# A change to a kernel

A Trainium2 kernel in raw Bass. Each change is traced through the code before it is run; then its result is given, and at the end why.

## The inputs

From the reference program:

~~~python
kernel_name = 'mk_adaln_attn_ffn_d1_seqx_r4_aaa5e3'
~~~

The reference program's inputs, by name, type and shape:

~~~text
x: float32 [64, 64, 256]
cond_64: float32 [64, 64]
fside_16xSxS_0: float32 [16, 64, 64]
mask_BxS_bk0: bool [64, 64]
L0_cond_wt: float32 [8, 256]
L0_cond_wg: float32 [8, 64]
L0_cond_w_gate: float32 [8, 256, 128]
L0_cond_w_up: float32 [8, 256, 128]
L0_cond_w_down: float32 [8, 128, 256]
L0_cond_sw_gate: float32 [256, 256]
L0_cond_sw_up: float32 [256, 256]
L0_cond_sw_down: float32 [256, 256]
L0_attn_Wq: float32 [256, 256]
L0_attn_Wk: float32 [256, 256]
L0_attn_Wv: float32 [256, 256]
L0_attn_Wo: float32 [256, 256]
L0_attn_rel_emb: float32 [32, 16]
L0_cond2_g_in: float32 [256]
L0_cond2_null_attn_bias: float32 [16]
L0_cond2_Wq: float32 [256, 1024]
L0_cond2_Wkv: float32 [256, 128]
L0_cond2_Wo: float32 [1024, 256]
L0_cond2_g_out: float32 [256]
L0_ffn_router_w: float32 [64, 256]
L0_ffn_correction_bias: float32 [64]
L0_ffn_up_w: float32 [64, 256, 128]
L0_ffn_down_w: float32 [64, 128, 256]
L0_ffn_shared_up_w: float32 [256, 512]
L0_ffn_shared_down_w: float32 [512, 256]
~~~

## The kernel

This version passes the check below. Parts that the changes do not touch are left out, as marked.

~~~python
import math
from contextlib import ExitStack
import numpy as np
import concourse.bass as bass
from concourse import mybir
F32 = mybir.dt.float32
U8 = mybir.dt.uint8
ALU = mybir.AluOpType
ACT = mybir.ActivationFunctionType
AX = mybir.AxisListType
P = 128
SEQS, S, D = 64, 64, 256
T = SEQS * S
NT = T // P
BT = 512
NB = T // BT
TPB = BT // P
SPB = BT // S
C = D // P
# ... lines 20 to 24 left out
H1, DK1 = 16, 16
H2, DH2 = 16, 64
J2 = H2 // 2
KN = S + 1
# ... lines 29 to 36 left out
GB = 4
# ... lines 38 to 44 left out
def bucket_runs():
# ... lines 46 to 51 left out
    runs, at = [], 0
    for i in range(1, REL + 1):
        if i == REL or bucket[i] != bucket[at]:
            runs.append((at, i, int(bucket[at])))
            at = i
    return runs
class Steps:
    def __init__(self, eng, sem, turn=0, per=0, start=0):
        self.eng, self.sem, self.per, self.k = eng, sem, per, 0
        self.base = turn * per + start if per else start
    def done(self, ins):
        self.k += 1
        ins.then_inc(self.sem, 1)
        self.eng.wait_ge(self.sem, self.base + self.k)
    def close(self):
        assert self.k == self.per, (self.k, self.per)
def wait(eng, sem, value):
    if not (isinstance(value, int) and value <= 0):
        eng.wait_ge(sem, value)
def turns(eng, n, body):
# ... lines 72 to 77 stand in the diff
    ctx = ExitStack()
    with ctx:
        def sb(name, shape, dt=F32):
            return ctx.enter_context(nc.sbuf_tensor(name, shape, dt))
        def sem(name):
            return ctx.enter_context(nc.semaphore(name))
        rel_rows = nc.dram_tensor("rel_rows", (S, H1, REL), F32).ap()
        x_slots = nc.dram_tensor("x_slots", (NBLK * P, ROW), F32).ap()
        y_rows = nc.dram_tensor("y_rows", (T * K2 + P, D), F32).ap()
        block_expert = nc.dram_tensor("block_expert", (3 * P,), I32).ap()
        ctx.enter_context(nc.allow_non_contiguous_dma(reason="a few columns of constants"))
        ps = ctx.enter_context(nc.psum_tensor("ps", [P, 8, 512], F32))
        wide = sb("wide", [P, E2 * D])
        feat = wide[:, 0:C * T].rearrange("p (c t) -> p c t", c=C)
        acc = sb("acc", [P, NT, D])
        att = wide[:, C * T:].rearrange("p (t d) -> p t d", d=D)
        ident = sb("ident", [P, P])
        comb1 = sb("comb1", [P, NT, N1])
        mv1 = sb("mv1", [P, NT, 2])
        rstd = sb("rstd", [P, NT])
        def make_identity(pool, seen, done):
            pool.memset(ident[:], 0.0).then_inc(seen, 1)
            pool.wait_ge(seen, 1)
            pool.affine_select(out=ident[:], in_=ident[:], compare_op=ALU.not_equal, fill=1.0, base=0,
                               pattern=[[-1, P]], channel_multiplier=1).then_inc(done, 1)
        def router1():
            ph = ExitStack()
            with ph:
                def sb(name, shape, dt=F32):
                    return ph.enter_context(nc.sbuf_tensor(name, shape, dt))
                def sem(name):
                    return ctx.enter_context(nc.semaphore("r1_" + name))
# ... lines 110 to 120 left out
                shifted, expd, dve_step = sem("shifted"), sem("expd"), sem("dve_step")
# ... lines 122 to 191 left out
        def experts(tag, n_exp, comb, comb_at, in_ws, down_w, gated):
# ... lines 193 to 195 left out
            PER = 2 * NB
            with ph:
                def sb(name, shape, dt=F32):
                    return ph.enter_context(nc.sbuf_tensor(tag + name, shape, dt))
                def sem(name):
                    return ctx.enter_context(nc.semaphore(tag + name))
                w_in = sb("w_in", [P, 2, n_in, C, P])
# ... lines 203 to 282 left out
                def _(dve):
                    def accumulate(n, turn, first):
                        w, b = n // NB, n % NB
                        if b == 0:
                            dve.tensor_copy(cexp[:, w, :], comb[:, :, bass.ds(turn * 2 + w + comb_at, 1)].rearrange(
                                "p t o -> p (t o)")).then_inc(c_ready, 1)
                            dve.wait_ge(c_ready, turn * 2 + w + 1)
                        dve.wait_ge(y_ps, turn * PER + n + 1)
                        for t in range(TPB):
                            tile = b * TPB + t
                            last = dve.scalar_tensor_tensor(acc[:, tile, :], y_bank(n, t), cexp[:, w, tile:tile + 1],
                                                            acc[:, tile, :], ALU.mult, ALU.add)
                        last.then_inc(y_used, 1)
                    def gate(n, turn, first):
                        dve.wait_ge(r_ready, turn * PER + n + 1)
                        if not (first and n < 2):
                            dve.wait_ge(y_ps, turn * PER + n - 1)
                        dve.tensor_tensor(r[:, n % 2, :], z_bank(0, n), r[:, n % 2, :], ALU.max).then_inc(leaky, 1)
                        dve.wait_ge(leaky, turn * PER + n + 1)
                        dve.tensor_tensor(h[:, n % 2, :], r[:, n % 2, :], z_bank(1, n), ALU.mult).then_inc(h_ready, 1)
                    def turn_body(turn, first=False, final=False):
                        for n in range(PER):
                            if gated:
                                if n + 1 < PER or not final:
# ... lines 307 to 311 left out
                    if TURNS > 2:
                        with dve.Fori(1, TURNS - 1) as turn:
                            turn_body(turn)
                    turn_body(TURNS - 1, final=True)
        def attention1():
            ph = ExitStack()
            with ph:
                def sb(name, shape, dt=F32):
                    return ph.enter_context(nc.sbuf_tensor("a1_" + name, shape, dt))
                def sem(name):
                    return ctx.enter_context(nc.semaphore("a1_" + name))
                wq, wk, wv, wo = (sb(n, [P, C, D]) for n in ("wq", "wk", "wv", "wo"))
                rel = sb("rel", [H1, BUCKETS])
                reld = sb("reld", [H1, REL])
# ... lines 326 to 332 stand in the diff
                kbd = sb("kbd", [P, 2, C, 2, 8, S])
                vbd = sb("vbd", [P, TPB, 8, 2, 2, DK1])
# ... lines 335 to 348 stand in the diff
                kbd_ready, s_ps, s_sh, e_ready, rs_ready = (
                    sem(n) for n in ("kbd_ready", "s_ps", "s_sh", "e_ready", "rs_ready"))
                pT_ps, pT_sb, o_ps, at_sb, aT_ps, aT_sb, yo_ps, tile_done, dve_step = (
                    sem(n) for n in ("pT_ps", "pT_sb", "o_ps", "at_sb", "aT_ps", "aT_sb", "yo_ps", "tile_done",
                                     "dve_step"))
                block = ph.enter_context(nc.Block())
                runs = bucket_runs()
                @block.sync
                def _(sp):
                    for dst, src in ((wq, wqT), (wk, wkT), (wv, wvT), (wo, woT)):
                        sp.dma_start(dst[:], src.rearrange("(c p) n -> p c n", p=P)).then_inc(w_in, 16)
                    sp.dma_start(rel[:], relT).then_inc(rel_in, 16)
                    sp.wait_ge(rel_sb, len(runs))
                    sp.dma_start(rel_rows.rearrange("q h r -> h q r"),
                                 reld[:].unsqueeze(1).to_broadcast([H1, S, REL])).then_inc(rel_out, 16)
                    sp.wait_ge(rel_out, 16)
                    for s in range(2):
# ... lines 366 to 378 stand in the diff
                    pool.wait_ge(own_step, 1)
                    pool.affine_select(out=own[:], in_=own[:], compare_op=ALU.is_ge, fill=0.0, base=0,
                                       pattern=[[-DK1, 8]], channel_multiplier=1).then_inc(own_step, 1)
                    pool.wait_ge(own_step, 2)
                    pool.affine_select(out=own[:], in_=own[:], compare_op=ALU.is_ge, fill=0.0, base=DK1 - 1,
# ... lines 384 to 409 stand in the diff
                                                 qT[:, c, t * P + s * S:t * P + (s + 1) * S],
# ... lines 411 to 491 stand in the diff
                    for lo, hi, bucket in runs:
                        dve.tensor_copy(reld[:, lo:hi], rel[:, bucket:bucket + 1].to_broadcast([H1, hi - lo])
# ... lines 494 to 556 stand in the diff
                tmp = ph.enter_context(nc.sbuf_tensor(tag + "tmp", [P, NT], F32))
                added = ctx.enter_context(nc.semaphore(tag + "added"))
                rooted = ctx.enter_context(nc.semaphore(tag + "rooted"))
                block = ph.enter_context(nc.Block())
                @block.vector
                def _(dve):
                    dve.tensor_scalar(tmp[:], mv1[:, :, 1], EPS, None, ALU.add).then_inc(added, 1)
                    dve.wait_ge(rooted, 1)
                    dve.reciprocal(rstd[:], tmp[:])
                @block.scalar
                def _(act):
                    act.wait_ge(added, 1)
                    act.activation(tmp[:], tmp[:], ACT.Sqrt).then_inc(rooted, 1)
        def attention2():
            ph = ExitStack()
            with ph:
                def sb(name, shape, dt=F32):
                    return ph.enter_context(nc.sbuf_tensor("a2_" + name, shape, dt))
                def sem(name):
                    return ctx.enter_context(nc.semaphore("a2_" + name))
                wq = sb("wq", [P, C, H2 * DH2])
                wkv = sb("wkv", [P, C, 2 * DH2])
                wkk = sb("wkk", [P, C, 2, DH2])
                wo = sb("wo", [P, J2, D])
                gin = sb("gin", [P, C])
                bias = sb("bias", [P, 2, J2, KN])
# ... lines 583 to 585 left out
                xb = sb("xb", [P, TPB, D])
# ... lines 587 to 590 left out
                sc = sb("sc", [P, 2, 2, 4, KN])
                mx = sb("mx", [P, 2, 8])
                rs = sb("rs", [P, 2, 8])
                pT = sb("pT", [KN, 2, 2, 4, P])
                oT = sb("oT", [P, J2, P])
                bst = sb("bst", [P, 6])
                mv = sb("mv", [P, 2])
# ... lines 598 to 600 left out
                w_in, small_in, bias_in, mask_in, bias2_in = (
                    sem(n) for n in ("w_in", "small_in", "bias_in", "mask_in", "bias2_in"))
                causal, madd_ready, kk_ready, null_ready = (
                    sem(n) for n in ("causal", "madd_ready", "kk_ready", "null_ready"))
                xb_ready, xT_ps, xT_act, xT_dve, q_ps, q_act, q_dve = (
                    sem(n) for n in ("xb_ready", "xT_ps", "xT_act", "xT_dve", "q_ps", "q_act", "q_dve"))
                kv_ps, k_sb, v_sb, bm_ready, s_ps, s_sh, s_add, e_ready, r_ready, p_ready = (
                    sem(n) for n in ("kv_ps", "k_sb", "v_sb", "bm_ready", "s_ps", "s_sh", "s_add", "e_ready",
                                     "r_ready", "p_ready"))
                pT_ps, pT_sb, o_ps, oT_sb, yo_ps, tile_done, dve_step = (
# ... lines 611 to 621 stand in the diff
                    sp.dma_start(wkv[:], wkv2.rearrange("(c p) n -> p c n", p=P)).then_inc(w_in, 16)
                    sp.dma_start(wo[:], wo2.rearrange("(j p) n -> p j n", p=P)).then_inc(w_in, 16)
                    sp.dma_start(gin[:], g_in).then_inc(small_in, 16)
                    for h in range(2):
                        sp.dma_start(bias[0:S, h, :, 0:S],
                                     bias2.rearrange("(j h) q k -> h q j k", h=2)[h]).then_inc(bias_in, 16)
                    for s in range(2):
                        for h in range(2):
                            sp.dma_start(bias[s * S:(s + 1) * S, h, :, S:KN],
                                         nbias.rearrange("(j h) -> h j", h=2)[h:h + 1].unsqueeze(2)
                                         .to_broadcast([S, J2, 1])).then_inc(bias2_in, 16)
                    for s in range(2):
                        sp.dma_start(mask8[s * S:(s + 1) * S],
                                     mask.rearrange("(t s) k -> s t k", s=2)[s:s + 1]
                                     .to_broadcast([S, NT, S])).then_inc(mask_in, 16)
                    for h in range(2):
                        sp.dma_start(k[h * DH2:(h + 1) * DH2, :, S:KN],
                                     cond[0, :].rearrange("(d o) -> d o", o=1).unsqueeze(1)
                                     .to_broadcast([DH2, SPB, 1])).then_inc(null_ready, 16)
                    sp.dma_start(v[S:KN, :, :], cond[1:2, :].unsqueeze(1).to_broadcast([1, SPB, DH2])
                                 ).then_inc(null_ready, 16)
                    sp.wait_ge(pad_ready, 1)
                    for i in range(NBLK // 8):
                        sp.dma_start(x_slots[i * 8 * P:(i + 1) * 8 * P, :].rearrange("(b p) d -> p b d", p=P),
                                     pad[:].unsqueeze(1).to_broadcast([P, 8, ROW])).then_inc(padded, 16)
                    sp.wait_ge(padded, NBLK // 8 * 16)
                @block.gpsimd
                def _(pool):
# ... lines 650 to 653 left out
                    pool.wait_ge(bias_in, 32)
                    for h in range(2):
                        pool.affine_select(out=bias[0:S, h, :, 0:S], in_=bias[0:S, h, :, 0:S], compare_op=ALU.is_ge,
# ... lines 657 to 661 left out
                    def bias_mask(n, w):
                        wait(pool, s_add, 2 * (n - 1))
                        pool.tensor_tensor(bm[:, w].rearrange("p h j k -> p (h j) k"),
                                           bias[:].rearrange("p h j k -> p (h j) k"),
# ... lines 666 to 685 left out
                def _(pe):
                    Q_BANK = (2, 3, 6, 7, 4, 5, 6, 7)
                    def scores(b, i):
# ... lines 689 to 704 left out
                    def transpose_x(b):
                        pe.wait_ge(xb_ready, b + 1)
                        wait(pe, s_add, b * HB - 1)
                        for c in range(C):
                            for t in range(TPB):
                                last = pe.transpose(ps[:, 2 + c, t * P:(t + 1) * P], xb[:, t, c * P:(c + 1) * P],
                                                    ident[:])
                        last.then_inc(xT_ps, 1)
# ... lines 713 to 738 left out
                    def transpose_p(b, i):
                        m, g = b * HB + i, i % 2
                        pe.wait_ge(p_ready, m + 1)
                        wait(pe, pT_sb, m)
                        for h in range(2):
                            for jj in range(4):
                                last = pe.transpose(ps[0:KN, 6 + h, jj * P:(jj + 1) * P], sc[:, g, h, jj, :], ident[:])
                        last.then_inc(pT_ps, 1)
                    def outputs(b, i):
# ... lines 748 to 758 left out
                    def project(b, t):
                        n = b * TPB + t
                        pe.wait_ge(oT_sb, 2 * n + 2)
                        wait(pe, tile_done, n)
                        for j in range(J2):
                            last = pe.matmul(ps[:, 1, 0:D], oT[:, j, :], wo[:, j, :],
                                             start=(j == 0), stop=(j == J2 - 1))
                        last.then_inc(yo_ps, 1)
# ... lines 767 to 774 left out
                    def body(b, final):
# ... lines 776 to 796 left out
                def _(act):
# ... lines 798 to 805 left out
                    def features_0(b):
                        act.wait_ge(xT_ps, b + 1)
                        act.activation(xT_[:, 0, :], ps[:, 2, :], ACT.Copy, scale=gin[:, 0:1]).then_inc(xT_act, 1)
# ... lines 809 to 815 left out
                    def exponential(b, i):
                        act.wait_ge(s_sh, b * HB + i + 1)
                        act.activation(sc[:, i % 2], sc[:, i % 2], ACT.Exp).then_inc(e_ready, 1)
# ... lines 819 to 827 left out
                    def body(b, final):
                        for i in range(HB):
                            transposed(b, i)
                            if i + 1 < HB:
                                exponential(b, i + 1)
                            if i + 2 == HB and not final:
                                features_0(b + 1)
                        if not final:
                            keys_and_queries(b + 1)
                            exponential(b + 1, 0)
                    blocks(act, body)
                @block.vector
                def _(dve):
# ... lines 841 to 845 left out
                    PER, AHEAD = TPB * 6, 2
# ... lines 847 to 854 left out
                    def features_1(b):
                        dve.wait_ge(xT_ps, b + 1)
                        dve.tensor_scalar(xT_[:, 1, :], ps[:, 3, :], gin[:, 1:2], None, ALU.mult).then_inc(xT_dve, 1)
# ... lines 858 to 867 left out
                    def shift(b, i, st):
# ... lines 869 to 880 left out
                    def row_sums(b, i, st):
                        g = i % 2
                        dve.wait_ge(e_ready, b * HB + i + 1)
                        st.done(dve.tensor_reduce(rs[:, g], sc[:, g].rearrange("p h j k -> p (h j) k"), AX.X, ALU.add))
                        dve.reciprocal(rs[:, g], rs[:, g]).then_inc(r_ready, 1)
                    def output(b, i):
                        g = i % 2
                        dve.wait_ge(o_ps, b * HB + i + 1)
                        wait(dve, yo_ps, b * TPB + i // 2)
                        dve.tensor_copy(oT[:, 4 * g:4 * g + 4, :].rearrange("p j q -> p (j q)"), ps[:, 0, :]
                                        ).then_inc(oT_sb, 1)
                    def projected(b, t, st):
                        n = b * TPB + t
                        dve.wait_ge(yo_ps, n + 1)
                        dve.tensor_copy(att[:, bass.ds(n, 1), :].rearrange("p o d -> p (o d)"), ps[:, 1, 0:D])
                        st.done(dve.bn_stats(bst[:], ps[:, 1, 0:D]))
                        dve.nop(nofuse=True)
                        st.done(dve.bn_aggr(mv[:], bst[:]))
                        dve.nop(nofuse=True)
                        dve.tensor_copy(mv1[:, bass.ds(n, 1), :].rearrange("p o d -> p (o d)"), mv[:]
                                        ).then_inc(tile_done, 1)
# ... lines 902 to 907 left out
                    def body(b, final):
# ... lines 909 to 931 left out
        def route():
            ph = ExitStack()
            with ph:
                def sb(name, shape, dt=F32):
                    return ph.enter_context(nc.sbuf_tensor("rt_" + name, shape, dt))
                def sem(name):
                    return ctx.enter_context(nc.semaphore("rt_" + name))
# ... lines 939 to 941 left out
                before = sb("before", [P, P])
# ... lines 943 to 957 left out
                sel = sb("sel", [P, TPB, E2])
# ... lines 959 to 988 left out
                lT_ps, lT_sb, l_ps, e_ready, sel_ready, rank_ps, rank_read, init = (
                    sem(n) for n in ("lT_ps", "lT_sb", "l_ps", "e_ready", "sel_ready", "rank_ps", "rank_read", "init"))
                sz_ps, r_ready, h_ready, sy_ps, sy_done, z_staged, w_staged, tables, tables_out, dve_step = (
# ... lines 992 to 1010 left out
                def _(pool):
# ... lines 1012 to 1021 left out
                    def body(b):
# ... lines 1023 to 1038 left out
                def _(pe):
                    pe.wait_ge(small_in, FILLS * 16)
                    pe.wait_ge(made, 5)
                    def body(b):
# ... lines 1043 to 1081 left out
                def _(act):
                    def body(b):
# ... lines 1084 to 1091 left out
                        act.activation(score[:], ps[:, 3, :].rearrange("p (t e) -> p t e", t=TPB)[:, :, 0:E2], ACT.Exp,
                                       scale=-1.0).then_inc(e_ready, 1)
# ... lines 1094 to 1107 left out
                def _(dve):
# ... lines 1109 to 1117 left out
                    PER = 47
                    def body(b):
# ... lines 1120 to 1232 left out
        def slot_experts():
            ph = ExitStack()
            with ph:
                def sb(name, shape, dt=F32):
                    return ph.enter_context(nc.sbuf_tensor("se_" + name, shape, dt))
                def sem(name):
                    return ctx.enter_context(nc.semaphore("se_" + name))
# ... lines 1240 to 1245 left out
                hT = sb("hT", [P, 2, GB, P])
# ... lines 1247 to 1253 left out
                t_ps, t_act, t_dve, z_ps, r_ready, h_ready, hT_ps, hT_sb, y_ps, y_act, y_dve = (
# ... lines 1255 to 1269 left out
                def _(sp):
                    sp.dma_start(be_row[:], block_expert.rearrange("(o n) -> o n", o=1)).then_inc(be_in, 16)
                    xv = x_slots.rearrange("(g b p) d -> g p b d", p=P, b=GB)
# ... lines 1273 to 1350 left out
                def _(act):
                    def turn(n, w, q, live):
# ... lines 1353 to 1366 left out
                        if live(3):
# ... lines 1368 to 1370 left out
                            for b in range(2):
                                last = act.activation(ys[:, (w - 3) % 2, b, :], ps[:, 4, b * D:(b + 1) * D], ACT.Copy,
                                                      scale=tail[:, (w - 3) % XR, b, 1:2])
# ... lines 1374 to 1405 left out
        def combine():
            ph = ExitStack()
            with ph:
                def sb(name, shape, dt=F32):
                    return ph.enter_context(nc.sbuf_tensor("cb_" + name, shape, dt))
                def sem(name):
                    return ctx.enter_context(nc.semaphore("cb_" + name))
# ... lines 1413 to 1417 left out
                summed, added, stored = sem("summed"), sem("added"), [sem("stored0"), sem("stored1")]
# ... lines 1419 to 1422 left out
                def _(sp):
                    def body(q):
                        for w in range(RING):
                            n = q * RING + w
                            wait(sp, summed, n - RING + 1)
                            sp.dma_start(got[:, w], yv[bass.ds(n, 1)].rearrange("o p k d -> p (o k) d")
                                         ).then_inc(here[w], 16)
                    turns(sp, NT // RING, body)
                @block.vector
                def _(dve):
                    def body(q):
# ... lines 1434 to 1447 left out
                def _(act):
                    def body(q):
                        for w in range(2):
                            act.wait_ge(added, q * 2 + w + 1)
                            act.dma_start(ov[bass.ds(q * 2 + w, 1)].rearrange("o p d -> p (o d)"), total[:, w, :]
                                          ).then_inc(stored[w], 16)
# ... lines 1454 to 1528 left out
~~~

## The check

Each version is built for the chip and then run in the instruction-level simulator with its race detector on. The run must end, and the outputs must be finite and agree with the reference within bounds. A version can fail by a data race, a semaphore race, a deadlock, NaN or inf, wrong values, a read of memory that it has not written, or a refusal by the build. The simulator fills memory that was never written with NaN and refuses most reads of bytes that still belong to an earlier tile. The race detector takes semaphore waits and drains, with what follows from them, as order. Queue order serves between TensorE's matmuls and transposes, except in the row-tile case below; on another engine it does not order a compute instruction's write after an earlier compute instruction's read, whatever the distance. It also counts as data races, when nothing orders them, two engines on one PSUM bank and 32-partition quadrant, reads included; two matmuls from different row tiles of one tiling mode into one bank and quadrant; and two Pool instructions in which different Q7 cores both read or both write the same 16 partitions, the cores being counted from each operand's start partition. A wait on an engine's compute instruction covers its earlier compute instructions. Most reads of SBUF or PSUM bytes last written under another tensor's name are refused, padding included.

## Change 1, to the kernel above

~~~diff
--- before.py
+++ after.py
@@ -72,6 +72,11 @@
     body(0)
     with eng.Fori(1, n) as i:
         body(i)
+def blocks(eng, body):
+    body(0, False)
+    with eng.Fori(1, NB - 1) as b:
+        body(b, False)
+    body(NB - 1, True)
 def build(nc, x, xT, condT, cond, bias2, mask, w1gate, w1up, w1down, wtT, wgT,
           wqT, wkT, wvT, woT, relT, g_in, nbias, wq2, wkv2, wo2, rwT, cbias, up2, down2,
           up2s, down2s, g_row, out):
@@ -326,7 +331,8 @@
                 bias = sb("bias", [P, H1, S])
                 own = sb("own", [P, 8])
                 xb = sb("xb", [P, TPB, D])
-                xres = sb("xres", [P, 2, TPB, D])
+                xres = sb("xres", [P, TPB, D])
+                xo = sb("xo", [P, 2, D])
                 hT = sb("hT", [P, C, BT])
                 qT = sb("qT", [P, C, BT])
                 kT = sb("kT", [P, C, BT])
@@ -335,14 +341,14 @@
                 sc = sb("sc", [P, 2, H1, S])
                 mx = sb("mx", [P, 2, H1])
                 rs = sb("rs", [P, 2, H1])
-                pT = sb("pT", [P, 8, P])
+                pT = sb("pT", [P, 2, 8, P])
                 at = sb("at", [P, D])
                 atT = sb("atT", [P, C, P])
                 bst = sb("bst", [P, 6])
                 mv = sb("mv", [P, 2])
                 w_in, rel_in, rel_sb, rel_out, bias_in, res_in = (
-                    sem(n) for n in ("w_in", "rel_in", "rel_sb", "rel_out", "bias_in", "res_in0"))
-                res_sem = [res_in, sem("res_in1")]
+                    sem(n) for n in ("w_in", "rel_in", "rel_sb", "rel_out", "bias_in", "res_in"))
+                s_add, added, kept = sem("s_add"), sem("added"), sem("kept")
                 own_step, own_ready, v_zero = sem("own_step"), sem("own_ready"), sem("v_zero")
                 xb_ready, hT_ps, hT_act, hT_dve = sem("xb_ready"), sem("hT_ps"), sem("hT_act"), sem("hT_dve")
                 qk_ps, qT_sb, kT_sb, v_ps, v_sb = sem("qk_ps"), sem("qT_sb"), sem("kT_sb"), sem("v_ps"), sem("v_sb")
@@ -366,13 +372,10 @@
                         diag = bass.AP(rel_rows.tensor, S - 1, [[H1 * REL - 1, S], [REL, H1], [1, S]])
                         sp.dma_start(bias[s * S:(s + 1) * S], diag).then_inc(bias_in, 16)
                     xv = x.rearrange("(t p) d -> p t d", p=P)
-                    for b in range(2):
-                        sp.dma_start(xres[:, b], xv[:, b * TPB:(b + 1) * TPB, :]).then_inc(res_sem[b], 16)
-                    with sp.Fori(0, NB // 2 - 1) as i:
-                        for w in range(2):
-                            sp.wait_ge(tile_done, (i * 2 + w + 1) * TPB)
-                            sp.dma_start(xres[:, w], xv[:, bass.ds((i * 2 + 2 + w) * TPB, TPB), :]
-                                         ).then_inc(res_sem[w], 16)
+                    def residual(b):
+                        wait(sp, added, b * TPB)
+                        sp.dma_start(xres[:], xv[:, bass.ds(b * TPB, TPB), :]).then_inc(res_in, 16)
+                    turns(sp, NB, residual)
                 @block.gpsimd
                 def _(pool):
                     pool.memset(own[:], 1.0).then_inc(own_step, 1)
@@ -384,26 +387,34 @@
                                        pattern=[[DK1, 8]], channel_multiplier=-1).then_inc(own_ready, 1)
                     pool.wait_ge(own_ready, 1)
                     pool.memset(vbd[:], 0.0).then_inc(v_zero, 1)
-                    with pool.Fori(0, NB) as b:
-                        pool.wait_ge(hT_ps, b)
+                    def hidden(b):
+                        wait(pool, hT_ps, b)
                         pool.tensor_copy(xb[:], acc[:, bass.ds(b * TPB, TPB), :]).then_inc(xb_ready, 1)
+                    def keys_apart(b, t):
                         pool.wait_ge(kT_sb, b * C + C)
-                        for t in range(TPB):
-                            if t < 2:
-                                pool.wait_ge(s_ps, b * TPB)
-                            else:
-                                pool.wait_ge(s_ps, b * TPB + t - 1)
-                            for c in range(C):
-                                kk = kT[:, c, t * P:(t + 1) * P].rearrange("p (s k) -> p s k", s=2)
-                                pool.tensor_tensor(kbd[:, t % 2, c], kk.unsqueeze(2).to_broadcast([P, 2, 8, S]),
-                                                   own[:].unsqueeze(1).unsqueeze(3).to_broadcast([P, 2, 8, S]),
-                                                   ALU.mult).then_inc(kbd_ready, 1)
+                        wait(pool, s_ps, b * TPB + t - 1)
+                        for c in range(C):
+                            kk = kT[:, c, t * P:(t + 1) * P].rearrange("p (s k) -> p s k", s=2)
+                            pool.tensor_tensor(kbd[:, t % 2, c], kk.unsqueeze(2).to_broadcast([P, 2, 8, S]),
+                                               own[:].unsqueeze(1).unsqueeze(3).to_broadcast([P, 2, 8, S]),
+                                               ALU.mult).then_inc(kbd_ready, 1)
+                    def body(b, final):
+                        for t in range(TPB):
+                            keys_apart(b, t)
+                            if t == 1 and not final:
+                                hidden(b + 1)
+                    hidden(0)
+                    blocks(pool, body)
                 @block.tensor
                 def _(pe):
                     def scores(b, t):
-                        pe.wait_ge(kbd_ready, (b * TPB + t + 1) * C)
+                        n = b * TPB + t
+                        pe.wait_ge(kbd_ready, (n + 1) * C)
                         if t >= 2:
-                            pe.wait_ge(s_sh, b * TPB + t - 1)
+                            pe.wait_ge(s_add, n - 1)
+                        else:
+                            pe.wait_ge(qT_sb, b * C + C)
+                            pe.wait_ge(kT_sb, b * C + C)
                         for c in range(C):
                             for s in range(2):
                                 last = pe.matmul(ps[s * S:(s + 1) * S, 2 + 2 * (t % 2) + c, :],
@@ -411,81 +422,152 @@
                                                  kbd[:, t % 2, c, s].rearrange("p h k -> p (h k)"),
                                                  start=True, stop=True)
                         last.then_inc(s_ps, 1)
-                    pe.wait_ge(w_in, 64)
-                    with pe.Fori(0, NB) as b:
+                    def transpose_x(b):
                         pe.wait_ge(xb_ready, b + 1)
-                        pe.wait_ge(tile_done, b * TPB)
+                        wait(pe, s_add, b * TPB - 1)
                         for c in range(C):
                             for t in range(TPB):
-                                last = pe.transpose(ps[:, c, t * P:(t + 1) * P], xb[:, t, c * P:(c + 1) * P], ident[:])
+                                last = pe.transpose(ps[:, 2 + c, t * P:(t + 1) * P], xb[:, t, c * P:(c + 1) * P],
+                                                    ident[:])
                         last.then_inc(hT_ps, 1)
+                    def queries_keys(b):
                         pe.wait_ge(hT_act, b + 1)
                         pe.wait_ge(hT_dve, b + 1)
-                        for i, w in enumerate((wq, wk)):
+                        wait(pe, s_add, b * TPB)
+                        for w, bank in ((wq, 4), (wk, 2)):
                             for m in range(C):
                                 for c in range(C):
-                                    last = pe.matmul(ps[:, 2 + 2 * i + m, :], w[:, c, m * P:(m + 1) * P], hT[:, c, :],
+                                    last = pe.matmul(ps[:, bank + m, :], w[:, c, m * P:(m + 1) * P], hT[:, c, :],
                                                      start=(c == 0), stop=(c == C - 1))
                                 last.then_inc(qk_ps, 1)
+                    def values(b):
+                        wait(pe, pT_sb, b * TPB)
                         for t in range(TPB):
                             for c in range(C):
-                                last = pe.matmul(ps[:, t // 2, (t % 2) * D:(t % 2 + 1) * D],
+                                last = pe.matmul(ps[:, 6 + t // 2, (t % 2) * D:(t % 2 + 1) * D],
                                                  hT[:, c, t * P:(t + 1) * P], wv[:, c, :],
                                                  start=(c == 0), stop=(c == C - 1))
                         last.then_inc(v_ps, 1)
-                        pe.wait_ge(qT_sb, b * C + C)
-                        pe.wait_ge(kT_sb, b * C + C)
-                        scores(b, 0)
-                        for t in range(TPB):
-                            n = b * TPB + t
-                            if t + 1 < TPB:
-                                scores(b, t + 1)
-                            pe.wait_ge(e_ready, n + 1)
+                    def transpose_p(b, t):
+                        n = b * TPB + t
+                        pe.wait_ge(e_ready, n + 1)
+                        if t == 0:
+                            pe.wait_ge(v_sb, b * 4 + 4)
+                        else:
                             pe.wait_ge(pT_sb, n)
-                            for j in range(8):
-                                last = pe.transpose(ps[:, 6 + j // 4, (j % 4) * P:(j % 4 + 1) * P],
-                                                    sc[:, t % 2, 2 * j:2 * j + 2, :].rearrange("p h k -> p (h k)"),
-                                                    ident[:])
-                            last.then_inc(pT_ps, 1)
-                            pe.wait_ge(pT_sb, n + 1)
-                            if t == 0:
-                                pe.wait_ge(v_sb, b * 4 + 4)
-                            for j in range(8):
-                                last = pe.matmul(ps[:, 0, j * 64:(j + 1) * 64], pT[:, j, :],
-                                                 vbd[:, t, j].rearrange("p s h d -> p (s h d)"),
-                                                 start=True, stop=True)
-                            last.then_inc(o_ps, 1)
-                            pe.wait_ge(at_sb, n + 1)
-                            for c in range(C):
-                                last = pe.transpose(ps[:, 1, c * P:(c + 1) * P], at[:, c * P:(c + 1) * P], ident[:])
-                            last.then_inc(aT_ps, 1)
-                            pe.wait_ge(aT_sb, n + 1)
-                            for c in range(C):
-                                last = pe.matmul(ps[:, 1, D:2 * D], atT[:, c, :], wo[:, c, :],
-                                                 start=(c == 0), stop=(c == C - 1))
-                            last.then_inc(yo_ps, 1)
+                        for j in range(8):
+                            last = pe.transpose(ps[:, 6 + j // 4, (j % 4) * P:(j % 4 + 1) * P],
+                                                sc[:, t % 2, 2 * j:2 * j + 2, :].rearrange("p h k -> p (h k)"),
+                                                ident[:])
+                        last.then_inc(pT_ps, 1)
+                    def outputs(b, t):
+                        n = b * TPB + t
+                        pe.wait_ge(pT_sb, n + 1)
+                        wait(pe, at_sb, n)
+                        for j in range(8):
+                            last = pe.matmul(ps[:, 0, j * 64:(j + 1) * 64], pT[:, t % 2, j, :],
+                                             vbd[:, t, j].rearrange("p s h d -> p (s h d)"),
+                                             start=True, stop=True)
+                        last.then_inc(o_ps, 1)
+                    def transpose_o(b, t):
+                        n = b * TPB + t
+                        pe.wait_ge(at_sb, n + 1)
+                        wait(pe, added, n)
+                        for c in range(C):
+                            last = pe.transpose(ps[:, 1, c * P:(c + 1) * P], at[:, c * P:(c + 1) * P], ident[:])
+                        last.then_inc(aT_ps, 1)
+                    def project(b, t):
+                        pe.wait_ge(aT_sb, b * TPB + t + 1)
+                        for c in range(C):
+                            last = pe.matmul(ps[:, 1, D:2 * D], atT[:, c, :], wo[:, c, :],
+                                             start=(c == 0), stop=(c == C - 1))
+                        last.then_inc(yo_ps, 1)
+                    pe.wait_ge(w_in, 64)
+                    transpose_x(0)
+                    queries_keys(0)
+                    values(0)
+                    scores(0, 0)
+                    scores(0, 1)
+                    def body(b, final):
+                        for t in range(TPB):
+                            transpose_p(b, t)
+                            if t >= 2:
+                                project(b, t - 2)
+                            if t >= 1:
+                                outputs(b, t - 1)
+                            if t + 2 < TPB:
+                                scores(b, t + 2)
+                            elif t + 2 == TPB and not final:
+                                transpose_x(b + 1)
+                            elif not final:
+                                queries_keys(b + 1)
+                            if t >= 1:
+                                transpose_o(b, t - 1)
+                        project(b, TPB - 2)
+                        outputs(b, TPB - 1)
+                        if not final:
+                            values(b + 1)
+                        transpose_o(b, TPB - 1)
+                        if not final:
+                            scores(b + 1, 0)
+                        project(b, TPB - 1)
+                        if not final:
+                            scores(b + 1, 1)
+                    blocks(pe, body)
                 @block.scalar
                 def _(act):
-                    with act.Fori(0, NB) as b:
+                    def features_0(b):
                         act.wait_ge(hT_ps, b + 1)
-                        act.copy(hT[:, 0, :], ps[:, 0, :]).then_inc(hT_act, 1)
+                        act.copy(hT[:, 0, :], ps[:, 2, :]).then_inc(hT_act, 1)
+                    def queries_keys(b):
                         for m in range(C):
                             act.wait_ge(qk_ps, b * 2 * C + m + 1)
-                            act.activation(qT[:, m, :], ps[:, 2 + m, :], ACT.Copy, scale=DK1 ** -0.5).then_inc(qT_sb, 1)
+                            act.activation(qT[:, m, :], ps[:, 4 + m, :], ACT.Copy, scale=DK1 ** -0.5).then_inc(qT_sb, 1)
                         for m in range(C):
                             act.wait_ge(qk_ps, b * 2 * C + C + m + 1)
-                            act.copy(kT[:, m, :], ps[:, 4 + m, :]).then_inc(kT_sb, 1)
-                        for t in range(TPB):
-                            n = b * TPB + t
-                            act.wait_ge(s_sh, n + 1)
-                            act.activation(sc[:, t % 2], sc[:, t % 2], ACT.Exp).then_inc(e_ready, 1)
-                            act.wait_ge(pT_ps, n + 1)
-                            act.wait_ge(o_ps, n)
-                            act.copy(pT[:].rearrange("p j q -> p (j q)"), ps[:, 6:8, :].rearrange("p a b -> p (a b)")
-                                     ).then_inc(pT_sb, 1)
-                            act.wait_ge(aT_ps, n + 1)
-                            act.wait_ge(yo_ps, n)
-                            act.copy(atT[:].rearrange("p c q -> p (c q)"), ps[:, 1, 0:C * P]).then_inc(aT_sb, 1)
+                            act.copy(kT[:, m, :], ps[:, 2 + m, :]).then_inc(kT_sb, 1)
+                    def exponential(b, t):
+                        act.wait_ge(s_sh, b * TPB + t + 1)
+                        act.activation(sc[:, t % 2], sc[:, t % 2], ACT.Exp).then_inc(e_ready, 1)
+                    def transposed_p(b, t):
+                        n = b * TPB + t
+                        act.wait_ge(pT_ps, n + 1)
+                        wait(act, o_ps, n - 1)
+                        act.copy(pT[:, t % 2].rearrange("p j q -> p (j q)"), ps[:, 6:8, :].rearrange("p a b -> p (a b)")
+                                 ).then_inc(pT_sb, 1)
+                    def transposed_o(b, t):
+                        n = b * TPB + t
+                        act.wait_ge(aT_ps, n + 1)
+                        wait(act, yo_ps, n)
+                        act.copy(atT[:].rearrange("p c q -> p (c q)"), ps[:, 1, 0:C * P]).then_inc(aT_sb, 1)
+                    def keep(b, t):
+                        n = b * TPB + t
+                        act.wait_ge(added, n + 1)
+                        act.nop(nofuse=True)
+                        act.copy(acc[:, bass.ds(n, 1), :].rearrange("p o d -> p (o d)"), xo[:, t % 2, :]).then_inc(kept, 1)
+                    features_0(0)
+                    queries_keys(0)
+                    exponential(0, 0)
+                    def body(b, final):
+                        for t in range(TPB):
+                            transposed_p(b, t)
+                            if t >= 3:
+                                keep(b, t - 3)
+                            if t + 1 < TPB:
+                                exponential(b, t + 1)
+                            if t + 2 == TPB and not final:
+                                features_0(b + 1)
+                            if t + 1 == TPB and not final:
+                                queries_keys(b + 1)
+                            if t >= 1:
+                                transposed_o(b, t - 1)
+                        keep(b, TPB - 3)
+                        transposed_o(b, TPB - 1)
+                        keep(b, TPB - 2)
+                        if not final:
+                            exponential(b + 1, 0)
+                        keep(b, TPB - 1)
+                    blocks(act, body)
                 @block.vector
                 def _(dve):
                     dve.wait_ge(rel_in, 16)
@@ -494,63 +576,89 @@
                                         ).then_inc(rel_sb, 1)
                     dve.wait_ge(v_zero, 1)
                     dve.wait_ge(bias_in, 32)
-                    PER = TPB * 7
+                    PER, AHEAD = TPB * 5, 3
+                    def features_1(b):
+                        dve.wait_ge(hT_ps, b + 1)
+                        dve.tensor_copy(hT[:, 1, :], ps[:, 3, :]).then_inc(hT_dve, 1)
+                    def values(b):
+                        dve.wait_ge(v_ps, b + 1)
+                        for s in range(2):
+                            for h in range(2):
+                                src = ps[s * S:(s + 1) * S, 6:8, :].rearrange("p a (t j h d) -> p (a t j) h d",
+                                                                              t=2, j=8, h=2)[:, :, h, :]
+                                dst = vbd[h * S:(h + 1) * S, :, :, s, h, :].rearrange("p t j d -> p (t j) d")
+                                dve.tensor_copy(dst, src).then_inc(v_sb, 1)
                     def shift(b, t, st):
                         n = b * TPB + t
                         dve.wait_ge(s_ps, n + 1)
-                        if t >= 2:
-                            dve.wait_ge(pT_ps, n - 1)
+                        wait(dve, pT_ps, n - 1)
                         q = sc[:, t % 2]
-                        st.done(dve.tensor_tensor(q.rearrange("p h k -> p (h k)"),
-                                                  ps[:, 2 + 2 * (t % 2):4 + 2 * (t % 2), :].rearrange("p a b -> p (a b)"),
-                                                  bias[:].rearrange("p h k -> p (h k)"), ALU.add))
+                        dve.tensor_tensor(q.rearrange("p h k -> p (h k)"),
+                                          ps[:, 2 + 2 * (t % 2):4 + 2 * (t % 2), :].rearrange("p a b -> p (a b)"),
+                                          bias[:].rearrange("p h k -> p (h k)"), ALU.add).then_inc(s_add, 1)
+                        dve.wait_ge(s_add, n + 1)
                         st.done(dve.tensor_reduce(mx[:, t % 2], q, AX.X, ALU.max))
                         dve.tensor_tensor(q, q, mx[:, t % 2].unsqueeze(2).to_broadcast([P, H1, S]), ALU.subtract
                                           ).then_inc(s_sh, 1)
-                    with dve.Fori(0, NB // 2) as i:
-                        for w in range(2):
-                            b = i * 2 + w
-                            st = Steps(dve, dve_step, b, PER)
-                            dve.wait_ge(hT_ps, b + 1)
-                            dve.tensor_copy(hT[:, 1, :], ps[:, 1, :]).then_inc(hT_dve, 1)
-                            dve.wait_ge(v_ps, b + 1)
-                            for s in range(2):
-                                for h in range(2):
-                                    src = ps[s * S:(s + 1) * S, 0:2, :].rearrange("p a (t j h d) -> p (a t j) h d",
-                                                                                  t=2, j=8, h=2)[:, :, h, :]
-                                    dst = vbd[h * S:(h + 1) * S, :, :, s, h, :].rearrange("p t j d -> p (t j) d")
-                                    dve.tensor_copy(dst, src).then_inc(v_sb, 1)
-                            shift(b, 0, st)
-                            for t in range(TPB):
-                                n = b * TPB + t
-                                if t + 1 < TPB:
-                                    shift(b, t + 1, st)
-                                dve.wait_ge(e_ready, n + 1)
-                                st.done(dve.tensor_reduce(rs[:, t % 2], sc[:, t % 2], AX.X, ALU.add))
-                                st.done(dve.reciprocal(rs[:, t % 2], rs[:, t % 2]))
-                                dve.wait_ge(o_ps, n + 1)
-                                dve.wait_ge(aT_ps, n)
-                                for s in range(2):
-                                    src = ps[s * S:(s + 1) * S, 0, :].rearrange(
-                                        "p (j s h d) -> p j s (h d)", j=8, s=2, h=2)[:, :, s, :]
-                                    src = src.rearrange("p j (h d) -> p j h d", h=2)
-                                    dst = at[s * S:(s + 1) * S, :].rearrange("p (j h d) -> p j h d", j=8, h=2)
-                                    sel = rs[s * S:(s + 1) * S, t % 2, :].rearrange("p (j h) -> p j h", h=2)
-                                    last = dve.tensor_tensor(dst, src, sel.unsqueeze(3).to_broadcast([S, 8, 2, DK1]),
-                                                             ALU.mult)
-                                last.then_inc(at_sb, 1)
-                                dve.wait_ge(yo_ps, n + 1)
-                                if t == 0:
-                                    dve.wait_ge(res_sem[w], i * 16 + 16)
-                                st.done(dve.tensor_tensor(xres[:, w, t, :], ps[:, 1, D:2 * D], xres[:, w, t, :], ALU.add))
-                                dve.tensor_copy(acc[:, bass.ds(n, 1), :].rearrange("p o d -> p (o d)"), xres[:, w, t, :])
-                                st.done(dve.bn_stats(bst[:], xres[:, w, t, :]))
-                                dve.nop(nofuse=True)
-                                st.done(dve.bn_aggr(mv[:], bst[:]))
-                                dve.nop(nofuse=True)
-                                dve.tensor_copy(mv1[:, bass.ds(n, 1), :].rearrange("p o d -> p (o d)"), mv[:]
-                                                ).then_inc(tile_done, 1)
+                    def row_sums(b, t, st):
+                        dve.wait_ge(e_ready, b * TPB + t + 1)
+                        st.done(dve.tensor_reduce(rs[:, t % 2], sc[:, t % 2], AX.X, ALU.add))
+                        st.done(dve.reciprocal(rs[:, t % 2], rs[:, t % 2]))
+                    def output(b, t):
+                        n = b * TPB + t
+                        dve.wait_ge(o_ps, n + 1)
+                        wait(dve, aT_ps, n)
+                        for s in range(2):
+                            src = ps[s * S:(s + 1) * S, 0, :].rearrange(
+                                "p (j s h d) -> p j s (h d)", j=8, s=2, h=2)[:, :, s, :]
+                            src = src.rearrange("p j (h d) -> p j h d", h=2)
+                            dst = at[s * S:(s + 1) * S, :].rearrange("p (j h d) -> p j h d", j=8, h=2)
+                            sel = rs[s * S:(s + 1) * S, t % 2, :].rearrange("p (j h) -> p j h", h=2)
+                            last = dve.tensor_tensor(dst, src, sel.unsqueeze(3).to_broadcast([S, 8, 2, DK1]),
+                                                     ALU.mult)
+                        last.then_inc(at_sb, 1)
+                    def projected(b, t, st):
+                        n = b * TPB + t
+                        dve.wait_ge(yo_ps, n + 1)
+                        wait(dve, kept, n - 1)
+                        if t == 0:
+                            dve.wait_ge(res_in, b * 16 + 16)
+                        dve.tensor_tensor(xo[:, t % 2, :], ps[:, 1, D:2 * D], xres[:, t, :], ALU.add).then_inc(added, 1)
+                        dve.wait_ge(added, n + 1)
+                        st.done(dve.bn_stats(bst[:], xo[:, t % 2, :]))
+                        dve.nop(nofuse=True)
+                        st.done(dve.bn_aggr(mv[:], bst[:]))
+                        dve.nop(nofuse=True)
+                        dve.tensor_copy(mv1[:, bass.ds(n, 1), :].rearrange("p o d -> p (o d)"), mv[:]
+                                        ).then_inc(tile_done, 1)
+                    st = Steps(dve, dve_step)
+                    features_1(0)
+                    values(0)
+                    shift(0, 0, st)
+                    row_sums(0, 0, st)
+                    def body(b, final):
+                        st = Steps(dve, dve_step, b, PER, AHEAD)
+                        for t in range(TPB):
+                            if t + 1 < TPB:
+                                shift(b, t + 1, st)
+                            if t >= 1:
+                                output(b, t - 1)
+                            if t >= 2:
+                                projected(b, t - 2, st)
+                            if t + 1 < TPB:
+                                row_sums(b, t + 1, st)
+                            if t + 2 == TPB and not final:
+                                features_1(b + 1)
+                        projected(b, TPB - 2, st)
+                        output(b, TPB - 1)
+                        if not final:
+                            values(b + 1)
+                            shift(b + 1, 0, st)
+                        projected(b, TPB - 1, st)
+                        if not final:
+                            row_sums(b + 1, 0, st)
                             st.close()
+                    blocks(dve, body)
         def deviations(tag):
             ph = ExitStack()
             with ph:
@@ -611,11 +719,6 @@
                     sem(n) for n in ("pT_ps", "pT_sb", "o_ps", "oT_sb", "yo_ps", "tile_done", "dve_step"))
                 HB = 2 * TPB
                 block = ph.enter_context(nc.Block())
-                def blocks(eng, body):
-                    body(0, False)
-                    with eng.Fori(1, NB - 1) as b:
-                        body(b, False)
-                    body(NB - 1, True)
                 @block.sync
                 def _(sp):
                     sp.dma_start(wq[:], wq2.rearrange("(c p) n -> p c n", p=P)).then_inc(w_in, 16)
~~~

### Trace

1. The hunks, in order.
- `blocks` moves to module level: block 0, a loop over 1..NB-2, then block NB-1.
- `xres` loses its double buffer. `xo` [P,2,D] is new, and `pT` gets two slots.
- `res_in` becomes one semaphore; `s_add`, `added` and `kept` are new.
- SP: `residual(b)` reloads `xres` after `added`.
- Pool: `hidden` (xb) and `keys_apart` (kbd) are split, with `hidden(b+1)` placed after t=1.
- PE: software-pipelined; hT moves to banks 2-3, q to 4-5, k to 2-3, v to 6-7. o stays in 0 and aT/yo in 1.
- ACT: the same pipeline, plus `keep`, which copies `xo` to `acc`.
- DVE: `shift`, `row_sums`, `output` and `projected` are reordered, with PER=20 and AHEAD=3.
- The local `blocks` of attention2 is removed.

2. Constants: T=4096, NT=32, NB=8, TPB=4, C=2. `blocks` covers 0, 1..6 and 7. attention2 sees the module-level name with the same body. `turns` visibly does `body(0)` and then a loop from 1.

3. Space: `xres` loses 4 KiB per partition, `xo` adds 2 KiB and `pT` adds 4 KiB, so growth is 2 KiB. The total cannot be formed because other allocations are left out.

4. Step counts: the prologue has 1 for the shift and 2 for row sums, giving 3 = AHEAD. A non-final body has 4 shifts (4), 4 row sums (8) and 4 projected (8), giving 20 = PER. Block 1 starts at base 23, after 3+20. `close()` is called only when not final. The counts agree.

5. Do the PSUM banks conflict?
- Banks 2-3: `scores(b,2)` waits `s_add >= 4b+1`, the read of tile 4b. `transpose_x(b+1)` waits `s_add >= 4b+3`, the read of tile 4b+2. Keys follow `hT_act` and `hT_dve`. `scores(b+1,0)` waits `kT_sb`.
- Banks 4-5: queries wait `s_add >= 4b+4`, and `scores(b+1,1)` follows `qT_sb`.
- Banks 6-7: `values(b+1)` waits `pT_sb >= 4b+4`, `transpose_p(b,0)` waits `v_sb`, and later ones wait `pT_sb >= n`.
- Bank 0: `wait(pe, at_sb, n)`.
- Bank 1: `transpose_o` waits `added >= n`, after the DVE read of yo n-1, and `project` waits `aT_sb`.
Each bank has one user at a time.

6. Does the pipeline deadlock? Block 0, by trips:
- t=0: PE transposes p0 and then scores tile 2 (needs `s_add` 1). ACT does p0 and exp 1, and DVE does shift 1 and row sums 1.
- t=1: PE does p1, outputs 0, scores 3 and `transpose_o` 0 (at_sb 1). DVE does shift 2 (s_ps 3, present) and then output 0 (o_ps 1, present). ACT exp 2 needs s_sh 3, present.
- t=2: PE project 0 needs aT_sb 1, given by ACT at t=1. `transpose_o` 1 needs at_sb 2 and added 1. DVE reaches output 1 and then projected 0 with yo_ps 1 present.
- t=3: queries wait hT_act and hT_dve, both issued at t=2 after hT_ps. ACT's q/k copies precede `transposed_o` 2, and PE issues the q/k matmuls before `transpose_o` 2.
- End: project 2, outputs 3, values 1, `transpose_o` 3, scores 4, project 3, scores 5. DVE's values and shift 4 need only the first five. ACT exp 4 precedes `keep` 3, so DVE row sums 4 can run.
Middle blocks repeat this with 4b added. The last one drops the next-block work on all engines alike. No cycle appears.

7. SBUF reuse across engines.
- `pT` slot: ACT waits o_ps n-1, the read of tile n-2.
- `kbd`: Pool waits s_ps n-1.
- `xb`: Pool waits hT_ps b+1 before `hidden(b+1)`.
- `hT`: rewritten after the next hT_ps, which PE issues after `values(b)`.
- `kT`: rewritten after s_add 4b+4, which follows Pool's kbd for tile 4b+3.
- `vbd`: v_ps of the next block follows `outputs(b,3)`.
- `at` waits aT_ps n, and `atT` waits yo_ps n.
- `xo`: kept n-1 covers ACT's read of n-2, and DVE's own `bn_stats` was waited on.
- `xres`: the next DMA waits `added >= 4b`, and only one DMA per `res_in` value is in flight.
All of these close.

8. Same-engine reuse on DVE. For `mx`, `shift` n+2 waits pT_ps n+1, which follows e_ready n+1 and so s_sh n+1, the subtract that read it. For `sc`, the row-sum read of tile n is waited on by `st.done` before shift n+2. Both close.

9. `rs` has two slots. `output(b,t)` reads `rs[.., t % 2, :]` through `sel` in two `tensor_tensor` instructions and ends with `last.then_inc(at_sb, 1)`. `row_sums(b,t+2)` writes the same slot with `tensor_reduce(rs[:, t % 2], ...)`. What orders that write after the read? At t=1 of block 0 the DVE sequence is `shift(0,2)`, `output(0,0)`, `row_sums(0,2)`. The only wait between the read of `rs[:,0]` and the write of `rs[:,0]` is `dve.wait_ge(e_ready, 3)`.

10. Could e_ready 3 imply at_sb 1? It is raised by ACT's exp of tile 2, which waits s_sh 3. DVE raises s_sh 3 in `shift(0,2)`, before `output(0,0)`. ACT's earlier instructions are `transposed_p(0,1)` (pT_ps 2, o_ps 0) and exp 1. pT_ps 2 comes from PE's `transpose_p(0,1)`, which waits e_ready 2 and pT_sb 1. PE's wait for at_sb 1 is in `transpose_o(0,0)`, later in its order, and that transpose's `aT_ps` is consumed by ACT only in `transposed_o(0,0)`, after exp 2. No path leads from the at_sb increment to the reduce. DVE itself has no wait on at_sb.

11. Does queue order help? The check states that outside TensorE, queue order does not order a compute instruction's write after an earlier compute instruction's read. The Trainium skill's VectorE page says a Vector instruction may start before an earlier one has finished unless held, and its hold model is no semaphore wait or explicit drain. The second read also covers partitions 64-127, which the reduce writes too. The pair stays unordered.

12. Other trips: at t=2, `output(0,1)` is followed by `projected(0,0)`, whose `dve.wait_ge(added, n + 1)` covers earlier DVE instructions, so `row_sums(0,3)` is ordered. `row_sums(b+1,0)` and `row_sums(b+1,1)` likewise come after projected waits. The gap is at t=1 of every block, where `if t >= 2` skips `projected`. The removed loop waited `yo_ps >= n+1` between the two, which implied at_sb.

13. Remaining places: `acc` tile writes by `keep` follow `added`, which descends from `xb_ready` of that block, so `hidden` has read them. `mv` and `bst` are separated by later DVE waits: the next shift, output or projected chain reaches tile n+1's `added` wait before `bst` is rewritten, and that wait covers the earlier `mv` copy.

14. The banks, counts and progress hold. The one fault is the write of `rs[:, 0]` by `row_sums(b,2)` against the read by `output(b,0)`, with no wait between them that follows from the read. It is present on every schedule, first in block 0. The forecast is a data race report on `rs`.

Verdict before the run: it fails with a data race (chance of passing: 5 in 100).

### Result

The version failed with a data race.

~~~text
RaceCondition: Single-core race (core 0)
WRITE(a1_rs) without proper synchronization with prior op READ(a1_rs) which is DVE instruction #621, but this WRITE is only synchronized with DVE instructions through #620.
Prior Instruction I-2480 : DVE TensorTensor wait:S[a1_o_ps]>=1 out=[dt.float32@a1_at_set:[[256, 64], [1, 256]]] in=[dt.float32@ps_set:[[4096, 64], [64, 8], [1, 32]], dt.float32@a1_rs_set:[[32, 64], [1, 16], [0, 16]]] op=AluOpType.mult 
Current Instruction I-2483 : DVE TensorReduce wait:S[a1_e_ready]>=3 out=[dt.float32@a1_rs_set:[[32, 128], [1, 16]]] in=[dt.float32@a1_sc_set:[[2048, 128], [64, 16], [1, 64]]] op=AluOpType.add axis=AxisListType.X  update:S[a1_dve_step]++1
~~~

## Trying a fix

Step 9 found this: the unsynchronized WRITE is I-2483, the `tensor_reduce` of `row_sums(0,2)` into `a1_rs`, behind `a1_e_ready` >= 3 only; the prior READ, I-2480 (DVE #621), is `output(0,0)`'s first multiply. `row_sums` itself must wait for `at_sb` of tile n-2.

~~~diff
--- before.py
+++ after.py
@@ -602,5 +602,7 @@
                                           ).then_inc(s_sh, 1)
                     def row_sums(b, t, st):
-                        dve.wait_ge(e_ready, b * TPB + t + 1)
+                        n = b * TPB + t
+                        dve.wait_ge(e_ready, n + 1)
+                        wait(dve, at_sb, n - 1)
                         st.done(dve.tensor_reduce(rs[:, t % 2], sc[:, t % 2], AX.X, ALU.add))
                         st.done(dve.reciprocal(rs[:, t % 2], rs[:, t % 2]))
~~~

`at_sb` reaches n-1 with the last multiply of `output` for tile n-2, and a wait on it covers the first multiply too. That output always stands earlier in DVE's order, so the new wait adds no cycle; tiles 0 and 1 of block 0 skip it. `Steps` counts and space stay as they were. The remaining risk is a second fault in a later block that this race hid; the printed waits show none. Chance of passing: 88 in 100.

The patched version passed the check.

The run confirms that the wait on `at_sb` in `row_sums` removes the report and that no other fault shows in the simulator; the patched version was not run on a chip. It cures the reported race by ordering each reduce after the last read of its `rs` slot. It adds an order only in the t=1 trip; at the other trips a wait already stood between that read and the reduce. The wait need not stand in `row_sums` itself: at t=1 a drain, or another wait that follows from that output, would serve between the two as well. The pipeline stays.

## Why change 1 failed

The deciding rule is the check's: on an engine other than TensorE, queue order does not put a compute instruction's write after an earlier compute instruction's read, whatever the distance, so a drain, or a wait that follows from the read, has to stand between them. Before the change, `dve.wait_ge(yo_ps, n + 1)` did that after every output.

On a chip, the Trainium skill's VectorE hold model would hold this reduce. The multiply before it starts at partition 64 (quadrant 2), in SBUF input and output; the reduce starts at partition 0 for both. It would start only after the reads finish, so only the checker objects, as far as that model goes. Not run on a chip.

The trace in hindsight. Step 10 decided the case by showing that no path leads from the `at_sb` increment to `e_ready` 3.

Step 11 cites the hold model without applying it; applied, the quadrant change from 2 to 0 holds the reduce, which leaves the checker's finding intact. Step 12 correctly names the protection in the passing kernel.

Step 3 left the space total open because of omitted allocations; that the build accepted it is now settled.

To carry over. When a software pipeline moves the reader of a reused buffer or drops a later wait, check for each trip, especially those where a guard such as `if t >= 2` skips a stage, that a drain, or a wait that follows from the last read, precedes the next write, even between compute instructions on the same queue of any engine but TensorE. A wait that merely stands between the two, as `e_ready` did here, is not enough.
